# GpSimd start-up of the mixture phase: constant set-up and the per-row inverse standard deviation

A Trainium2 kernel in raw Bass, reviewed for correctness before it was run.

## The reference

~~~python
import numpy as np
import jax
import jax.numpy as jnp
def _softmax(x, axis=-1):
    return jax.nn.softmax(x, axis=axis)
def _gelu(x):
    return jax.nn.gelu(x, approximate=True)
def _silu(x):
    return jax.nn.silu(x)
def _sigmoid(x):
    return jax.nn.sigmoid(x)
def _layernorm(x, axis=-1, eps=1e-05):
    m = jnp.mean(x, axis=axis, keepdims=True)
    v = jnp.var(x, axis=axis, keepdims=True)
    return (x - m) / jnp.sqrt(v + eps)
def _scatter_add(tgt, idx, src, axis=0):
    return tgt.at[idx].add(src)
def _segment_sum(src, seg, n):
    return jax.ops.segment_sum(src, seg, n)
kernel_name = 'mk_sandwich_d1_jaxref_r4_ad9cb4'
def setup_inputs(seed: int=0):
    np.random.seed(seed)
    _w = jnp.asarray
    def _L0_attn_setup():
        import jax, jax.numpy as jnp
        import numpy as np
        D_MODEL, N_HEADS = (256, 16)
        D_H = D_MODEL // N_HEADS
        D_HR = D_H // 2
        D_LATENT = 64
        THETA = 10000.0
        def rope(x, theta=THETA):
            S, d = (x.shape[-2], x.shape[-1])
            inv = theta ** (-jnp.arange(0, d, 2, dtype=jnp.float32) / d)
            ang = jnp.arange(S, dtype=jnp.float32)[:, None] * inv
            cos, sin = (jnp.cos(ang), jnp.sin(ang))
            x1, x2 = (x[..., 0::2], x[..., 1::2])
            r1 = x1 * cos - x2 * sin
            r2 = x1 * sin + x2 * cos
            return jnp.stack([r1, r2], axis=-1).reshape(x.shape)
        key = jax.random.key(seed)
        ks = jax.random.split(key, 9)
        s = lambda fan_in: 1.0 / np.sqrt(fan_in)
        return {'x': jax.random.normal(ks[0], (4, 512, D_MODEL), jnp.float32), 'W_DQ': jax.random.normal(ks[1], (D_MODEL, D_LATENT), jnp.float32) * s(D_MODEL), 'W_UQ': jax.random.normal(ks[2], (D_LATENT, N_HEADS * D_H), jnp.float32) * s(D_LATENT), 'W_QR': jax.random.normal(ks[3], (D_LATENT, N_HEADS * D_HR), jnp.float32) * s(D_LATENT), 'W_DKV': jax.random.normal(ks[4], (D_MODEL, D_LATENT), jnp.float32) * s(D_MODEL), 'W_UK': jax.random.normal(ks[5], (D_LATENT, N_HEADS * D_H), jnp.float32) * s(D_LATENT), 'W_UV': jax.random.normal(ks[6], (D_LATENT, N_HEADS * D_H), jnp.float32) * s(D_LATENT), 'W_KR': jax.random.normal(ks[7], (D_MODEL, D_HR), jnp.float32) * s(D_MODEL), 'W_O': jax.random.normal(ks[8], (N_HEADS * D_H, D_MODEL), jnp.float32) * s(N_HEADS * D_H)}
    _L0_attn_in = _L0_attn_setup()
    def _L0_ffn_setup():
        import jax, jax.numpy as jnp
        import numpy as np
        B, N, D = (4, 1024, 256)
        E, K, H, ITERS = (8, 2, 64, 2)
        DT = 0.1
        C = 2 * D
        def _gelu(x):
            return jax.nn.gelu(x, approximate=False)
        def _inl(ctrl, xs, vs, mu):
            a, b, g = jnp.split(ctrl, 3, axis=-1)
            v_next = jax.nn.sigmoid(a) * vs - jax.nn.softplus(b) * (xs - mu)
            x_next = xs + DT * jax.nn.sigmoid(g) * v_next
            return (x_next, v_next)
        def _experts(ctx, idx, w1, b1, w2, b2):
            out = jnp.zeros((ctx.shape[0], w2.shape[2]), ctx.dtype)
            for e in range(E):
                h = _gelu(ctx @ w1[e] + b1[e])
                o = h @ w2[e] + b2[e]
                out = out + jnp.where((idx == e)[:, None], o, jnp.float32(0))
            return out
        def _forward(x, integration_weight, mu, router_w1, router_b1, router_w2, router_b2, halt_w1, halt_b1, halt_w2, halt_b2, expert_w1, expert_b1, expert_w2, expert_b2, shared_w1, shared_b1, shared_w2, shared_b2, shared_weight, refine_w1, refine_b1, refine_w2, refine_b2):
            b, n, d = x.shape
            xf = x.reshape(b * n, d)
            logits = _gelu(xf @ router_w1 + router_b1) @ router_w2 + router_b2
            probs = jax.nn.softmax(logits, axis=-1)
            topk_p, topk_i = jax.lax.top_k(probs, K)
            topk_p = topk_p / jnp.sum(topk_p, axis=-1, keepdims=True)
            flat_idx = topk_i.reshape(-1)
            flat_w = topk_p.reshape(-1, 1)
            v = jnp.zeros_like(xf)
            integrated = xf
            for _ in range(ITERS):
                ctx = jnp.concatenate([integrated, v], axis=-1)
                shared_ctrl = _gelu(ctx @ shared_w1 + shared_b1) @ shared_w2 + shared_b2
                x_sh, v_sh = _inl(shared_ctrl, integrated, v, mu)
                sw = jax.nn.sigmoid(shared_weight)
                ctx_e = jnp.repeat(ctx, K, axis=0)
                x_e = jnp.repeat(integrated, K, axis=0)
                v_e = jnp.repeat(v, K, axis=0)
                ctrl = _experts(ctx_e, flat_idx, expert_w1, expert_b1, expert_w2, expert_b2)
                x_r, v_r = _inl(ctrl, x_e, v_e, mu)
                x_r = (x_r * flat_w).reshape(-1, K, d).sum(axis=1)
                v_r = (v_r * flat_w).reshape(-1, K, d).sum(axis=1)
                x_next = sw * x_sh + (1.0 - sw) * x_r
                v_next = sw * v_sh + (1.0 - sw) * v_r
                halt = jax.nn.sigmoid(_gelu(integrated @ halt_w1 + halt_b1) @ halt_w2 + halt_b2)
                integrated = integrated + halt * (x_next - integrated)
                v = v + halt * (v_next - v)
            refined = _gelu(integrated @ refine_w1 + refine_b1) @ refine_w2 + refine_b2
            out = xf + integration_weight * refined
            return out.reshape(b, n, d)
        key = jax.random.key(seed)
        ks = jax.random.split(key, 12)
        rn = lambda k, s, sc=0.02: jax.random.normal(k, s, dtype=jnp.float32) * sc
        z = lambda s: jnp.zeros(s, jnp.float32)
        return {'x': jax.random.normal(ks[0], (B, N, D), dtype=jnp.float32), 'integration_weight': jnp.full((D,), 0.5, jnp.float32), 'mu': z((D,)), 'router_w1': rn(ks[1], (D, D // 4)), 'router_b1': z((D // 4,)), 'router_w2': rn(ks[2], (D // 4, E)), 'router_b2': z((E,)), 'halt_w1': rn(ks[3], (D, D // 4)), 'halt_b1': z((D // 4,)), 'halt_w2': rn(ks[4], (D // 4, 1)), 'halt_b2': z((1,)), 'expert_w1': rn(ks[5], (E, C, H)), 'expert_b1': z((E, H)), 'expert_w2': rn(ks[6], (E, H, 3 * D)), 'expert_b2': z((E, 3 * D)), 'shared_w1': rn(ks[7], (C, H)), 'shared_b1': z((H,)), 'shared_w2': rn(ks[8], (H, 3 * D)), 'shared_b2': z((3 * D,)), 'shared_weight': jnp.float32(0.5), 'refine_w1': rn(ks[9], (D, 2 * D)), 'refine_b1': z((2 * D,)), 'refine_w2': rn(ks[10], (2 * D, D)), 'refine_b2': z((D,))}
    _L0_ffn_in = _L0_ffn_setup()
    _d = {'L0_attn_x': _L0_attn_in['x'], 'L0_attn_W_DQ': _L0_attn_in['W_DQ'], 'L0_attn_W_UQ': _L0_attn_in['W_UQ'], 'L0_attn_W_QR': _L0_attn_in['W_QR'], 'L0_attn_W_DKV': _L0_attn_in['W_DKV'], 'L0_attn_W_UK': _L0_attn_in['W_UK'], 'L0_attn_W_UV': _L0_attn_in['W_UV'], 'L0_attn_W_KR': _L0_attn_in['W_KR'], 'L0_attn_W_O': _L0_attn_in['W_O'], 'L0_ffn_integration_weight': _L0_ffn_in['integration_weight'], 'L0_ffn_mu': _L0_ffn_in['mu'], 'L0_ffn_router_w1': _L0_ffn_in['router_w1'], 'L0_ffn_router_b1': _L0_ffn_in['router_b1'], 'L0_ffn_router_w2': _L0_ffn_in['router_w2'], 'L0_ffn_router_b2': _L0_ffn_in['router_b2'], 'L0_ffn_halt_w1': _L0_ffn_in['halt_w1'], 'L0_ffn_halt_b1': _L0_ffn_in['halt_b1'], 'L0_ffn_halt_w2': _L0_ffn_in['halt_w2'], 'L0_ffn_halt_b2': _L0_ffn_in['halt_b2'], 'L0_ffn_expert_w1': _L0_ffn_in['expert_w1'], 'L0_ffn_expert_b1': _L0_ffn_in['expert_b1'], 'L0_ffn_expert_w2': _L0_ffn_in['expert_w2'], 'L0_ffn_expert_b2': _L0_ffn_in['expert_b2'], 'L0_ffn_shared_w1': _L0_ffn_in['shared_w1'], 'L0_ffn_shared_b1': _L0_ffn_in['shared_b1'], 'L0_ffn_shared_w2': _L0_ffn_in['shared_w2'], 'L0_ffn_shared_b2': _L0_ffn_in['shared_b2'], 'L0_ffn_shared_weight': _L0_ffn_in['shared_weight'], 'L0_ffn_refine_w1': _L0_ffn_in['refine_w1'], 'L0_ffn_refine_b1': _L0_ffn_in['refine_b1'], 'L0_ffn_refine_w2': _L0_ffn_in['refine_w2'], 'L0_ffn_refine_b2': _L0_ffn_in['refine_b2']}
    _x0 = _d['L0_attn_x']
    _d['L0_attn_x'] = jax.random.normal(jax.random.fold_in(jax.random.key(seed), 1), (8, 1024, 256), dtype=_x0.dtype)
    del _x0
    return _d
def reference(L0_attn_x, L0_attn_W_DQ, L0_attn_W_UQ, L0_attn_W_QR, L0_attn_W_DKV, L0_attn_W_UK, L0_attn_W_UV, L0_attn_W_KR, L0_attn_W_O, L0_ffn_integration_weight, L0_ffn_mu, L0_ffn_router_w1, L0_ffn_router_b1, L0_ffn_router_w2, L0_ffn_router_b2, L0_ffn_halt_w1, L0_ffn_halt_b1, L0_ffn_halt_w2, L0_ffn_halt_b2, L0_ffn_expert_w1, L0_ffn_expert_b1, L0_ffn_expert_w2, L0_ffn_expert_b2, L0_ffn_shared_w1, L0_ffn_shared_b1, L0_ffn_shared_w2, L0_ffn_shared_b2, L0_ffn_shared_weight, L0_ffn_refine_w1, L0_ffn_refine_b1, L0_ffn_refine_w2, L0_ffn_refine_b2):
    def _L0_attn_ref(x, W_DQ, W_UQ, W_QR, W_DKV, W_UK, W_UV, W_KR, W_O):
        import jax, jax.numpy as jnp
        import numpy as np
        D_MODEL, N_HEADS = (256, 16)
        D_H = D_MODEL // N_HEADS
        D_HR = D_H // 2
        D_LATENT = 64
        THETA = 10000.0
        def rope(x, theta=THETA):
            S, d = (x.shape[-2], x.shape[-1])
            inv = theta ** (-jnp.arange(0, d, 2, dtype=jnp.float32) / d)
            ang = jnp.arange(S, dtype=jnp.float32)[:, None] * inv
            cos, sin = (jnp.cos(ang), jnp.sin(ang))
            x1, x2 = (x[..., 0::2], x[..., 1::2])
            r1 = x1 * cos - x2 * sin
            r2 = x1 * sin + x2 * cos
            return jnp.stack([r1, r2], axis=-1).reshape(x.shape)
        B, S, _ = x.shape
        d_qk = D_H + D_HR
        c_q = x @ W_DQ
        Qc = (c_q @ W_UQ).reshape(B, S, N_HEADS, D_H).transpose(0, 2, 1, 3)
        Qr = (c_q @ W_QR).reshape(B, S, N_HEADS, D_HR).transpose(0, 2, 1, 3)
        Qr = rope(Qr)
        c_kv = x @ W_DKV
        Kc = (c_kv @ W_UK).reshape(B, S, N_HEADS, D_H).transpose(0, 2, 1, 3)
        Kr = rope((x @ W_KR)[:, None, :, :])
        Kr = jnp.broadcast_to(Kr, (B, N_HEADS, S, D_HR))
        V = (c_kv @ W_UV).reshape(B, S, N_HEADS, D_H).transpose(0, 2, 1, 3)
        Q = jnp.concatenate([Qc, Qr], axis=-1)
        K = jnp.concatenate([Kc, Kr], axis=-1)
        scores = jnp.einsum('bhqd,bhkd->bhqk', Q, K)
        scores = jnp.clip(scores, -80.0, 80.0)
        causal = jnp.tril(jnp.ones((S, S), dtype=bool))
        scores = jnp.where(causal, scores, -jnp.inf)
        weights = jax.nn.softmax(scores / jnp.sqrt(jnp.float32(d_qk)), axis=-1)
        attn = jnp.einsum('bhqk,bhkd->bhqd', weights, V)
        attn = attn.transpose(0, 2, 1, 3).reshape(B, S, N_HEADS * D_H)
        return attn @ W_O
    def _L0_ffn_ref(x, integration_weight, mu, router_w1, router_b1, router_w2, router_b2, halt_w1, halt_b1, halt_w2, halt_b2, expert_w1, expert_b1, expert_w2, expert_b2, shared_w1, shared_b1, shared_w2, shared_b2, shared_weight, refine_w1, refine_b1, refine_w2, refine_b2):
        import jax, jax.numpy as jnp
        import numpy as np
        B, N, D = (4, 1024, 256)
        E, K, H, ITERS = (8, 2, 64, 2)
        DT = 0.1
        C = 2 * D
        def _gelu(x):
            return jax.nn.gelu(x, approximate=False)
        def _inl(ctrl, xs, vs, mu):
            a, b, g = jnp.split(ctrl, 3, axis=-1)
            v_next = jax.nn.sigmoid(a) * vs - jax.nn.softplus(b) * (xs - mu)
            x_next = xs + DT * jax.nn.sigmoid(g) * v_next
            return (x_next, v_next)
        def _experts(ctx, idx, w1, b1, w2, b2):
            out = jnp.zeros((ctx.shape[0], w2.shape[2]), ctx.dtype)
            for e in range(E):
                h = _gelu(ctx @ w1[e] + b1[e])
                o = h @ w2[e] + b2[e]
                out = out + jnp.where((idx == e)[:, None], o, jnp.float32(0))
            return out
        def _forward(x, integration_weight, mu, router_w1, router_b1, router_w2, router_b2, halt_w1, halt_b1, halt_w2, halt_b2, expert_w1, expert_b1, expert_w2, expert_b2, shared_w1, shared_b1, shared_w2, shared_b2, shared_weight, refine_w1, refine_b1, refine_w2, refine_b2):
            b, n, d = x.shape
            xf = x.reshape(b * n, d)
            logits = _gelu(xf @ router_w1 + router_b1) @ router_w2 + router_b2
            probs = jax.nn.softmax(logits, axis=-1)
            topk_p, topk_i = jax.lax.top_k(probs, K)
            topk_p = topk_p / jnp.sum(topk_p, axis=-1, keepdims=True)
            flat_idx = topk_i.reshape(-1)
            flat_w = topk_p.reshape(-1, 1)
            v = jnp.zeros_like(xf)
            integrated = xf
            for _ in range(ITERS):
                ctx = jnp.concatenate([integrated, v], axis=-1)
                shared_ctrl = _gelu(ctx @ shared_w1 + shared_b1) @ shared_w2 + shared_b2
                x_sh, v_sh = _inl(shared_ctrl, integrated, v, mu)
                sw = jax.nn.sigmoid(shared_weight)
                ctx_e = jnp.repeat(ctx, K, axis=0)
                x_e = jnp.repeat(integrated, K, axis=0)
                v_e = jnp.repeat(v, K, axis=0)
                ctrl = _experts(ctx_e, flat_idx, expert_w1, expert_b1, expert_w2, expert_b2)
                x_r, v_r = _inl(ctrl, x_e, v_e, mu)
                x_r = (x_r * flat_w).reshape(-1, K, d).sum(axis=1)
                v_r = (v_r * flat_w).reshape(-1, K, d).sum(axis=1)
                x_next = sw * x_sh + (1.0 - sw) * x_r
                v_next = sw * v_sh + (1.0 - sw) * v_r
                halt = jax.nn.sigmoid(_gelu(integrated @ halt_w1 + halt_b1) @ halt_w2 + halt_b2)
                integrated = integrated + halt * (x_next - integrated)
                v = v + halt * (v_next - v)
            refined = _gelu(integrated @ refine_w1 + refine_b1) @ refine_w2 + refine_b2
            out = xf + integration_weight * refined
            return out.reshape(b, n, d)
        return _forward(x, integration_weight, mu, router_w1, router_b1, router_w2, router_b2, halt_w1, halt_b1, halt_w2, halt_b2, expert_w1, expert_b1, expert_w2, expert_b2, shared_w1, shared_b1, shared_w2, shared_b2, shared_weight, refine_w1, refine_b1, refine_w2, refine_b2)
    x = L0_attn_x
    x = x + _layernorm(_L0_attn_ref(_layernorm(x, axis=-1), L0_attn_W_DQ, L0_attn_W_UQ, L0_attn_W_QR, L0_attn_W_DKV, L0_attn_W_UK, L0_attn_W_UV, L0_attn_W_KR, L0_attn_W_O), axis=-1)
    x = x + _layernorm(_L0_ffn_ref(_layernorm(x, axis=-1), L0_ffn_integration_weight, L0_ffn_mu, L0_ffn_router_w1, L0_ffn_router_b1, L0_ffn_router_w2, L0_ffn_router_b2, L0_ffn_halt_w1, L0_ffn_halt_b1, L0_ffn_halt_w2, L0_ffn_halt_b2, L0_ffn_expert_w1, L0_ffn_expert_b1, L0_ffn_expert_w2, L0_ffn_expert_b2, L0_ffn_shared_w1, L0_ffn_shared_b1, L0_ffn_shared_w2, L0_ffn_shared_b2, L0_ffn_shared_weight, L0_ffn_refine_w1, L0_ffn_refine_b1, L0_ffn_refine_w2, L0_ffn_refine_b2), axis=-1)
    return x
_drawn_inputs = setup_inputs
def setup_inputs(seed=0):
    import zlib
    import numpy as np
    out = dict(_drawn_inputs(seed))
    spreads = {'L0_ffn_integration_weight': (0.5, 0.6),
     'L0_ffn_mu': (0.0, 2.0),
     'L0_ffn_router_b1': (0.0, 2.0),
     'L0_ffn_router_b2': (0.0, 2.0),
     'L0_ffn_halt_b1': (0.0, 2.0),
     'L0_ffn_expert_b1': (0.0, 2.0),
     'L0_ffn_expert_b2': (0.0, 2.0),
     'L0_ffn_shared_b1': (0.0, 2.0),
     'L0_ffn_shared_b2': (0.0, 2.0),
     'L0_ffn_refine_b1': (0.0, 0.8),
     'L0_ffn_refine_b2': (0.0, 0.377)}
    factors = {'L0_ffn_router_w1': 51.346,
     'L0_ffn_router_w2': 37.448,
     'L0_ffn_halt_w1': 8.0,
     'L0_ffn_halt_w2': 8.0,
     'L0_ffn_expert_w1': 43.178,
     'L0_ffn_expert_w2': 36.894,
     'L0_ffn_shared_w1': 25.025,
     'L0_ffn_shared_w2': 8.0,
     'L0_ffn_refine_w1': 3.594,
     'L0_ffn_refine_w2': 3.34}
    for name, (base, spread) in spreads.items():
        noise = np.random.default_rng([zlib.crc32(name.encode()), seed]).standard_normal(out[name].shape)
        drawn = base * np.exp(spread * noise) if base else spread * noise
        out[name] = jnp.asarray(drawn.astype(out[name].dtype))
    for name, factor in factors.items():
        out[name] = (out[name] * factor).astype(out[name].dtype)
    return out
~~~

## The kernel before

This version failed with a data race:

~~~text
RaceCondition: Single-core race (core 0)
READ(half_neg_f) without proper synchronization with prior op WRITE(half_neg_f) which is Pool instruction #152, but this READ is only synchronized with Pool instructions through #150.
Prior Instruction I-12735 :  PL Memset out=[dt.float32@half_neg_f_set:[[4, 128], [1, 4]]] mode=Const constant=3204448256  update:S[f_cleared]++1
Current Instruction I-12737 :  PL TensorTensor wait:S[f_stats_ready]>=1 out=[dt.float32@row_scale_set+64:[[128, 128], [1, 4]]] in=[dt.float32@veps_f_set:[[4, 128], [1, 4]], dt.float32@half_neg_f_set:[[4, 128], [1, 4]]] op=AluOpType.pow  update:S[f_rstd_ready]++1
~~~

Parts that the change does not touch are left out, as marked.

~~~python
from contextlib import ExitStack
import numpy as np
import concourse.bass as bass
from concourse import mybir
F32 = mybir.dt.float32
F32R = mybir.dt.float32r
F16 = mybir.dt.float16
BF16 = mybir.dt.bfloat16
F8 = mybir.dt.float8e4
ALU = mybir.AluOpType
ACT = mybir.ActivationFunctionType
P = 128
BATCH, SEQ, D = 8, 1024, 256
TOKENS = BATCH * SEQ
TILES = SEQ // P
HEADS, HEAD, ROPE_DIM = 16, 16, 8
GROUPS = HEADS // 4
CHUNKS = SEQ // 512
CLIP = 80.0
EPS = 1e-5
QK_UP = 16.0
PV_LAG = 3
PROB_SETS = 4
BLOCK = 512
BT = BLOCK // P
EXPERTS, HIDDEN = 8, 64
MC = EXPERTS * HIDDEN // P
HALF_STEP = 0.05
G3 = 3 * D
S_ROWS = 97
FULL = 3
EDGE, SHARED = 3, 4
# ... lines 33 to 38 left out
class Late:
    WIDTH = 14592
    def __init__(self, nc, ctx):
        def sb(name, shape, dt=F32):
            return ctx.enter_context(nc.sbuf_tensor(name, shape, dt))
# ... lines 44 to 63 left out
        self.x1_stored = ctx.enter_context(nc.semaphore("x1_stored"))
        self.split = ctx.enter_context(nc.semaphore("late_split"))
    SPLITS = 10
# ... lines 67 to 108 left out
def attention(nc, late, x_dram, consts_dram, w_dram, late_dram, x1_dram):
# ... lines 110 to 116 left out
    BLOCKS = 3
    K_ORDER, Q_ORDER = (0, 0, 1), (0, 1, 0)
    STACK_DMAS = 4 * BLOCKS
    SCRATCH_DMAS = 6
    steps = [(g, c, j) for g in range(GROUPS) for c in range(CHUNKS) for j in range(4 * c + 4)]
    STEPS = len(steps)
    ACCS = GROUPS * CHUNKS
    ALL_STEPS = BATCH * STEPS
    ALL_ACCS = BATCH * ACCS
# ... lines 126 to 128 left out
    PROJECTION = {3: ("XT", 0, 0), 4: ("XT", 0, 1), 7: ("KR", 0, 0), 8: ("LAT", 0, 0), 11: ("QR", 0, 0), 12: ("QR", 0, 1),
# ... lines 130 to 132 left out
    OUTPUT = {1: ("OT", 0, 0), 2: ("OT", 0, 1), 5: ("OR", 0, 0), 6: ("OR", 0, 1),
# ... lines 134 to 142 left out
    ON_ACT = ("XT", "LAT", "KH", "QH", "V", "OT", "OR")
    ON_DVE = ("XT", "LAT", "KR", "QR", "KH", "QH", "OT")
    act_value = {job: n + 1 for n, job in enumerate([job for job in jobs if job[0] in ON_ACT])}
    dve_value = {job: n + 1 for n, job in enumerate([job for job in jobs if job[0] in ON_DVE])}
    TICKS = range(-2 * STEPS, ALL_STEPS + STEPS)
    with ExitStack() as ctx:
        def sb(name, shape, dt=F32):
            return ctx.enter_context(nc.sbuf_tensor(name, shape, dt))
        def sem(name):
            return ctx.enter_context(nc.semaphore(name))
        psum = ctx.enter_context(nc.psum_tensor("psum_a", [P, 8, 512], F32))
        ACC_BANK, WORK_BANK = 4, 6
# ... lines 155 to 189 left out
        heads_dram = nc.dram_tensor("heads_scratch", (2, 2, 2, 2 * P, SEQ), F16, kind="Internal").ap()
        q_rope_dram = nc.dram_tensor("q_rope_scratch", (2, 2, P, SEQ), F16, kind="Internal").ap()
        k_rope_dram = nc.dram_tensor("k_rope_scratch", (2, 2, dr, SEQ), F16, kind="Internal").ap()
# ... lines 193 to 200 left out
        ident_in = sem("ident_in")
        cleared = sem("cleared")
        weights_ready = sem("weights_ready")
        acc_cleared = sem("acc_cleared")
# ... lines 205 to 234 left out
        N_WEIGHTS = 14
        POOL_STEPS_HALF = 5
        @block.sync
        def _(sp):
            sp.dma_start(x_in[:], x_v[0]).then_inc(x_loaded, 16)
            sp.dma_start(ident[:], consts_dram["ident"]).then_inc(ident_in, 16)
            for dst, src in ((raw_latent[:, :, 0:64], w_dram["W_DQ"].rearrange("(k p) n -> p k n", p=P)),
# ... lines 242 to 249 left out
                sp.dma_start(dst, src).then_inc(weights_in, 16)
            sp.wait_ge(cleared, 1)
            sp.dma_start(raw_kr[:, :, 0:dr], w_dram["W_KR"].rearrange("(k p) n -> p k n", p=P)).then_inc(weights_in, 16)
            def write_scratch(b, half):
# ... lines 254 to 312 left out
        def _(pool):
            pool.memset(raw_kr, 0.0)
            pool.memset(tri[:], exp_hi)
            pool.memset(half_neg[:], -0.5).then_inc(cleared, 1)
            pool.wait_ge(cleared, 1)
            pool.memset(v[:, :, :, :, dh:dh + 1], 1.0)
            pool.affine_select(out=tri[:], in_=tri[:], compare_op=ALU.is_ge, fill=0.0, base=0,
                               pattern=[[0, 4], [1, P]], channel_multiplier=-1).then_inc(cleared, 1)
            steps_made = [0]
            def then_wait(ins):
# ... lines 323 to 376 left out
        def _(act):
            def read_out(job):
# ... lines 379 to 396 left out
                if kind == "V":
                    if b >= 2:
                        act.wait_ge(pv_done, STEPS * (b - 1))
                    if b < 2:
                        act.wait_ge(cleared, 2)
                    t = 4 * half + 2 * i
                    dst = v[:, b % 2, t:t + 2, :, 0:dh]
# ... lines 404 to 628 left out
        def _(pe):
            pe.wait_ge(ident_in, 16)
            pe.wait_ge(weights_ready, 3)
            pe.wait_ge(cleared, 2)
            pe.wait_ge(acc_cleared, 1)
            def product(out, w_hi, w_lo, x_hi, x_lo, start, stop):
# ... lines 635 to 686 left out
                last.then_inc(job_done, 1)
            def scores(s, u):
                b, (g, c, j) = s // STEPS, steps[s % STEPS]
                q0 = 128 * max(0, j - 4 * c)
                if u == 0 and (c, j) == (0, 0):
                    pe.wait_ge(stacked[g], 16 * STACK_DMAS * (b + 1))
                if s >= 1:
                    pe.wait_ge(exp_done, 2 * (s - 1) + u + 1)
                for n in range(2 * u, 2 * u + 2):
                    h = 4 * g + n
                    last = pe.matmul(psum[:, n, q0:512], k_stack[:, h, 128 * j:128 * j + 128],
                                     q_stack[:, h, 512 * c + q0:512 * c + 512], start=True, stop=True)
                last.then_inc(scores_ready, 1)
            def weigh(s):
                b, (g, c, j) = s // STEPS, steps[s % STEPS]
                gci = b * ACCS + g * CHUNKS + c
                q0 = 128 * max(0, j - 4 * c)
                if s % STEPS == 0:
                    pe.wait_ge(act_evac, act_value[("V", b, 1, 1)])
                if j == 0 and gci >= 2:
                    pe.wait_ge(attn_ready, gci - 1)
                pe.wait_ge(clip_done, s + 1)
                for u in range(4):
                    last = pe.matmul(psum[32 * u:32 * u + dh + 1, ACC_BANK + gci % 2, q0:512], v[:, b % 2, j, 4 * g + u, :],
                                     probs[:, s % PROB_SETS, u, q0:512], start=(j == 0), stop=(j == 4 * c + 3))
                last.then_inc(pv_done, 1)
            def turn(gci):
                pe.wait_ge(acc_copied, gci + 1)
                for t in range(4):
                    last = pe.transpose(psum[:, ACC_BANK + gci % 2, 128 * t:128 * t + 128],
                                        acc_sb[:, gci % 2, 128 * t:128 * t + 128], ident[:])
                last.then_inc(acc_turned, 1)
            for tick in TICKS:
                if 0 <= tick < ALL_STEPS:
                    scores(tick, 0)
                if 0 <= tick - PV_LAG < ALL_STEPS:
                    weigh(tick - PV_LAG)
                if 0 <= tick < ALL_STEPS:
                    scores(tick, 1)
                for gci in range(ALL_ACCS):
                    if last_tick(gci) + PV_LAG + 1 == tick:
                        turn(gci)
                if tick in job_at:
                    run(job_at[tick])
def mixture(nc, late, x1_dram, xf_dram, row_scale):
    blk_v = x1_dram.rearrange("(i t p) d -> i p t d", p=P, t=BT)
    xf_v = xf_dram.rearrange("(i t p) d -> i p t d", p=P, t=BT)
    BLOCKS = TOKENS // BLOCK
    SLOTS = 3
    XS, MASKS = 4, 3
    mean, rstd = row_scale[:, 0], row_scale[:, 1]
    groups = [(0, 0)] + [g for k in range(BLOCKS - 1) for g in ((k + 1, 0), (k, 1))] + [(BLOCKS - 1, 1)]
    first_unit = {g: BT * i for i, g in enumerate(groups)}
    UNITS = BT * len(groups)
    def unit_of(n):
        return (*groups[n // BT], n % BT)
    def beside(gi):
        if gi == 0:
            return "first", 1
        if gi % 2 == 1:
            return ("second", gi // 2) if gi + 1 < len(groups) else ("none", 0)
        return ("first", gi // 2 + 1) if gi // 2 + 1 < BLOCKS else ("second", BLOCKS - 1)
    def hid_set(k, it):
        return 1 - it if (k, it) in ((0, 0), (BLOCKS - 1, 1)) else it
    def first_x(k):
        return [("XT", k, 0, 0), ("XT", k, 0, 1)]
    def first_layer(k):
        return [[("RT", k, 0, 0), ("H", k, 0, SHARED), ("LG", k, 0, 0), ("H", k, 0, EDGE)],
                [("HT", k, 0, 0), ("H", k, 0, 0), ("H", k, 0, 1), ("MT", k, 0, 0), ("SP", k, 0, 0)],
                [("SP", k, 0, 1), ("SP", k, 0, 3), ("H", k, 0, 2)] + [("SP", k, 0, i) for i in (5, 2, 7, 4, 9, 6, 8)]]
    def fills(gi):
        kind, k = beside(gi)
        if kind == "first":
            return [first_x(k)] + first_layer(k)
        if kind == "second":
            x_t = [("XT", k, 1, c) for c in range(4)]
            early = 2 if 0 < k < BLOCKS - 1 else 0
            return [x_t[:early], x_t[early:], [("H", k, 1, SHARED), ("H", k, 1, EDGE), ("H", k, 1, 0)],
                    [("HT", k, 1, 0), ("H", k, 1, 1), ("H", k, 1, 2)]]
        return [[], [], [], []]
    order = first_x(0) + sum(first_layer(0), []) + fills(0)[0]
    for gi in range(len(groups)):
        behind = fills(gi)[1:] + (fills(gi + 1)[0:1] if gi + 1 < len(groups) else [[]])
        for t in range(BT):
            order += [("slot", BT * gi + t, s) for s in range(SLOTS)] + behind[t]
    jobs = [item for item in order if item[0] != "slot"]
    number = {job: n for n, job in enumerate(jobs)}
    def on_act(job):
        return job[0] in ("XT", "RT", "H", "LG", "HT") or job[0] == "SP" and job[3] % 2 == 0
    def on_dve(job):
        return job[0] in ("XT", "MT") or job[0] == "SP" and job[3] % 2 == 1
    act_value = {job: n + 1 for n, job in enumerate([job for job in jobs if on_act(job)])}
    dve_value = {job: n + 1 for n, job in enumerate([job for job in jobs if on_dve(job)])}
    hidden = [job for job in jobs if job[0] == "H" and job[3] != SHARED]
    GELS = 3
    gel_turn = {job: n for n, job in enumerate(hidden)}
    lower_value, made = {}, 0
    for job in hidden:
        made += 2 if job[3] == EDGE else 1
        lower_value[job] = made
    shared = [job for job in jobs if job[0] == "H" and job[3] == SHARED]
    shared_turn = {job: n for n, job in enumerate(shared)}
    with ExitStack() as ctx:
        def sb(name, shape, dt=F32):
            return ctx.enter_context(nc.sbuf_tensor(name, shape, dt))
        def sem(name):
            return ctx.enter_context(nc.semaphore(name))
        psum = ctx.enter_context(nc.psum_tensor("psum_f", [P, 8, 512], F32))
        B_BANK, AG_BANK = 3, 5
        soft_psum = psum[:, B_BANK:B_BANK + 2, :].rearrange("p a n -> p (a n)")
        ident, w1, w2, w2y, w2z, ws2, wr1 = late.ident, late.w1, late.w2, late.w2y, late.w2z, late.ws2, late.wr1
        b1, br1, wr2, br2 = late.b1, late.br1, late.wr2, late.br2
        halt_w2, halt_b2, mu, mu_col, share = late.halt_w2, late.halt_b2, late.mu, late.mu_col, late.share
        spread_w, lower_no = late.spread_w, late.lower_no
        soft_b = sb("soft_b", [P, 2, SLOTS, D])
        half_neg = sb("half_neg_f", [P, BT])
        one_gelu = sb("one_gelu", [P, 2])
        xs = sb("xs", [P, XS, BT, D])
        vs = sb("vs", [P, 2, BT, D])
        masks = sb("masks", [P, MASKS, 2, 5, BLOCK], F8)
        mask_cols = sb("mask_cols", [P, BLOCK], BF16)
        hid = sb("hid", [P, 2, 2, 5, BLOCK], F32R)
        shid = sb("shid", [P, 2, 2, BLOCK], F32R)
        ctx_t = sb("ctx_t", [P, 2, 4, BLOCK], F32R)
        gel = sb("gel", [P, GELS + 1, BLOCK])
        picked = sb("picked", [P, 2, 2, 2, 4, P], F32R)
        gates = sb("gates", [P, 2, SLOTS, 2 * D])
        terms = sb("terms", [P, SLOTS, 2, D])
        router_h = sb("router_h", [HIDDEN, BLOCK])
        onehot = sb("onehot", [P, BT, P])
        alpha = sb("alpha", [P, 2, BT, SLOTS])
        coef = sb("coef", [P, 2, 2, BT, SLOTS])
        gap = sb("gap", [P, 2, BT])
        haltv = sb("haltv", [P, 2, 2, BT])
        stats = sb("stats_f", [P, BT, 6])
        moments = sb("moments_f", [P, 3, BT])
        veps = sb("veps_f", [P, BT])
        lg_in = sb("lg_in", [P, BT, EXPERTS])
        lg = sb("lg", [P, BT, EXPERTS])
        above = sb("above", [P, BT, EXPERTS, EXPERTS])
        level = sb("level", [P, BT, EXPERTS, EXPERTS])
        rank = sb("rank", [P, BT, EXPERTS])
        chosen = sb("chosen", [P, BT, EXPERTS])
        earlier = sb("earlier", [P, BT, EXPERTS])
        cleared = sem("f_cleared")
        split_step = sem("f_split_step")
        weights_ready = sem("f_weights_ready")
        share_tanh = sem("f_share_tanh")
        x_loaded = [sem(f"f_x_loaded{q}") for q in range(XS)]
        mu_part = sem("f_mu_part")
        xf_stored = [sem(f"f_xf_stored{q}") for q in range(XS)]
        stats_ready = sem("f_stats_ready")
        rstd_ready = sem("f_rstd_ready")
        xn_ready = sem("f_xn_ready")
        job_done = sem("f_job_done")
        act_read = sem("f_act_read")
        dve_read = sem("f_dve_read")
        dve_step = sem("f_dve_step")
        lower_made = sem("f_lower_made")
        shared_lower_made = sem("f_shared_lower_made")
        onehot_ready = sem("f_onehot_ready")
        gap_ready = sem("f_gap_ready")
        gap_tanh = sem("f_gap_tanh")
        upper_picked = sem("f_upper_picked")
        lower_picked = sem("f_lower_picked")
        slot_done = sem("f_slot_done")
        gate_read = sem("f_gate_read")
        b_read = sem("f_b_read")
        unit_done = sem("f_unit_done")
        def bank(job):
            return psum[:, number[job] % 3, :]
        def job_ready(eng, job):
            eng.wait_ge(job_done, number[job] + 1)
        def act_took(eng, job):
            eng.wait_ge(act_read, act_value[job])
        def dve_took(eng, job):
            eng.wait_ge(dve_read, dve_value[job])
        def bank_read(eng, job):
            (dve_took if on_dve(job) else act_took)(eng, job)
        def tile_of(t):
            return slice(P * t, P * t + P)
        block = ctx.enter_context(nc.Block())
        @block.sync
        def _(sp):
            sp.wait_ge(late.x1_stored, 16 * XS)
            for k in range(XS):
                sp.dma_start(xs[:, k], blk_v[k]).then_inc(x_loaded[k], 16)
            sp.wait_ge(late.x1_stored, 16 * BLOCKS)
            for k in range(BLOCKS):
                sp.wait_ge(unit_done, first_unit[k, 1] + BT)
                sp.dma_start(xf_v[k], xs[:, k % XS]).then_inc(xf_stored[k % XS], 16)
                if k + XS < BLOCKS:
                    sp.wait_ge(xf_stored[k % XS], 16 * (k // XS + 1))
                    sp.dma_start(xs[:, k % XS], blk_v[k + XS]).then_inc(x_loaded[k % XS], 16)
            for q in range(XS):
                sp.wait_ge(xf_stored[q], 16 * len(range(q, BLOCKS, XS)))
        @block.gpsimd
        def _(pool):
            pool.memset(one_gelu[:], 0.0)
            pool.memset(half_neg[:], -0.5).then_inc(cleared, 1)
            def x_scale(k):
                pool.wait_ge(stats_ready, k + 1)
                pool.tensor_tensor(rstd[:, k], veps[:], half_neg[:], ALU.pow).then_inc(rstd_ready, 1)
            def lower_parts(job):
                _, k, it, m = job
                act_took(pool, job)
                up, low, g = hid[:, hid_set(k, it), 0], hid[:, hid_set(k, it), 1], gel[:, gel_turn[job] % GELS]
                if m == EDGE:
                    pool.tensor_tensor(low[0:64, 4], g[0:64], up[0:64, 0].bitcast(F32), ALU.subtract).then_inc(lower_made, 1)
                    pool.wait_ge(lower_made, lower_value[job] - 1)
                    pool.tensor_tensor(low[64:128, 0], g[64:128], up[64:128, 4].bitcast(F32), ALU.subtract).then_inc(lower_made, 1)
                    pool.wait_ge(lower_made, lower_value[job])
                else:
                    pool.tensor_tensor(low[:, 1 + m], g, up[:, 1 + m].bitcast(F32), ALU.subtract).then_inc(lower_made, 1)
            x_scale(0)
            pool.wait_ge(weights_ready, 1)
            for m in (EDGE, *range(FULL)):
                lower_parts(("H", 0, 0, m))
            x_scale(1)
            for n in range(UNITS):
                gi, t = divmod(n, BT)
                kind, k = beside(gi)
                hidden_jobs = [job for job in fills(gi)[1 + t] if job in gel_turn] if t < BT - 1 else []
                if t == 3 and kind == "first" and k + 1 < BLOCKS:
                    x_scale(k + 1)
                for job in hidden_jobs:
                    lower_parts(job)
        @block.scalar
        def _(act):
            act.wait_ge(cleared, 1)
            act.wait_ge(late.split, late.SPLITS)
            act.activation(share[:, 1:2], share[:, 0:1], ACT.Tanh, scale=0.5).then_inc(share_tanh, 1)
            act.wait_ge(weights_ready, 1)
            def read_out(job):
                kind, k, it, i = job
                src = bank(job)
                job_ready(act, job)
                if kind == "XT":
                    act.activation(ctx_t[:, 0, i], src, ACT.Copy, scale=-1.0 if i < 2 else 1.0).then_inc(act_read, 1)
                if kind == "RT":
                    act.activation(router_h[:], src[0:HIDDEN], ACT.Gelu, bias=br1[:]).then_inc(act_read, 1)
                if kind == "LG":
                    if k > 0:
                        act.wait_ge(onehot_ready, k)
                    act.activation(lg_in[:], src[:, 0:BT * EXPERTS].rearrange("p (t e) -> p t e", t=BT), ACT.Copy).then_inc(act_read, 1)
                if kind == "HT":
                    act.activation(haltv[:, hid_set(k, it), 0], src[:, 0:BT], ACT.Tanh, bias=halt_b2[:], scale=0.5).then_inc(act_read, 1)
                if kind == "SP":
                    s, place = divmod(i, 5)
                    act.activation(masks[:, k % MASKS, s, place], src, ACT.Copy, saturate=False).then_inc(act_read, 1)
                if kind == "H" and i == SHARED:
                    turn = shared_turn[job]
                    if turn > 0:
                        act.wait_ge(shared_lower_made, turn)
                    b = b1[:, SHARED:SHARED + 1]
                    act.activation(gel[:, GELS], src, ACT.Gelu, bias=b)
                    act.activation(shid[0:64, hid_set(k, it), 1], src[0:64], ACT.Gelu, bias=b[0:64])
                    act.activation(shid[0:64, hid_set(k, it), 0], src[0:64], ACT.Gelu, bias=b[0:64]).then_inc(act_read, 1)
                if kind == "H" and i != SHARED:
                    turn = gel_turn[job]
                    if turn >= GELS:
                        act.wait_ge(lower_made, lower_value[hidden[turn - GELS]])
                    b = b1[:, i:i + 1]
                    up, low = hid[:, hid_set(k, it), 0], hid[:, hid_set(k, it), 1]
                    act.activation(gel[:, turn % GELS], src, ACT.Gelu, bias=b)
                    if i == EDGE:
                        act.activation(up[0:64, 0], src[0:64], ACT.Gelu, bias=b[0:64])
                        act.activation(low[64:128, 4], src[0:64], ACT.Gelu, bias=b[0:64])
                        act.activation(low[0:64, 0], src[64:128], ACT.Gelu, bias=b[64:128])
                        act.activation(up[64:128, 4], src[64:128], ACT.Gelu, bias=b[64:128]).then_inc(act_read, 1)
                    else:
                        act.activation(up[:, 1 + i], src, ACT.Gelu, bias=b).then_inc(act_read, 1)
            def gate(n, s):
                it = unit_of(n)[1]
                first = D if it == 0 else 0
                if s == 0 and n >= 2:
                    act.wait_ge(unit_done, n - 1)
                act.wait_ge(slot_done, SLOTS * n + s + 1)
                act.activation(gates[:, n % 2, s, first:2 * D], psum[:, AG_BANK + s, first:2 * D], ACT.Tanh,
                               scale=0.5).then_inc(gate_read, 1)
            def softplus(n, slots):
                act.wait_ge(slot_done, SLOTS * n + slots.stop)
                if n == 0:
                    act.wait_ge(late.x1_stored, 16 * BLOCKS)
                src = soft_psum[:, slots.start * D:slots.stop * D]
                act.activation(soft_b[:, n % 2, slots], src.rearrange("p (s n) -> p s n", n=D), ACT.Softplus).then_inc(b_read, 1)
            for item in order:
                if item[0] == "slot":
                    _, n, s = item
                    if s == 0:
                        gate(n, 0)
                    if s == 1:
                        gate(n, 1)
                        softplus(n, slice(0, 2))
                    if s == 2:
                        softplus(n, slice(2, 3))
                        act.activation(one_gelu[:, 1:2], one_gelu[:, 0:1], ACT.Gelu)
                        gate(n, 2)
                elif on_act(item):
                    read_out(item)
                if item[0] == "MT":
                    k = item[1]
                    act.wait_ge(gap_ready, k + 1)
                    act.activation(gap[:, 1], gap[:, 0], ACT.Tanh, scale=0.5).then_inc(gap_tanh, 1)
        @block.vector
        def _(dve):
            dve.wait_ge(late.split, late.SPLITS)
            split = [0]
            def after(ins):
                split[0] += 1
                ins.then_inc(split_step, 1)
                dve.wait_ge(split_step, split[0])
            dve.memset(onehot[:], 0.0)
            after(dve.memset(terms[:], 0.0))
            zeros = terms[:].rearrange("p s a n -> p (s a n)")[:, 0:BLOCK]
            for q in range(2):
                dve.tensor_scalar(shid[64:128, q, 1], zeros[64:128], 1.0, None, ALU.add)
                dve.tensor_scalar(hid[64:128, q, 0, 0], zeros[64:128], 1.0, None, ALU.add)
                dve.tensor_scalar(hid[0:64, q, 0, 4], zeros[0:64], 1.0, None, ALU.add)
            def first_values():
                dve.wait_ge(share_tanh, 1)
                dve.tensor_scalar(share[:, 2:3], share[:, 1:2], -0.25, 0.25, ALU.mult, ALU.add)
                dve.tensor_scalar(share[:, 3:4], share[:, 1:2], 0.25, -0.25, ALU.mult, ALU.add)
                for q in range(2):
                    last = dve.tensor_scalar(alpha[:, q, :, 0], share[:, 1:2].to_broadcast([P, BT]), 0.5, 0.5, ALU.mult, ALU.add)
                after(last)
                dve.wait_ge(mu_part, 1)
                dve.tensor_tensor(b1[:], b1[:], psum[:, 0, 0:5], ALU.add)
                after(dve.tensor_tensor(br1[:], br1[:], psum[0:HIDDEN, 0, 5:6], ALU.add))
                dve.sem_inc(weights_ready, 2)
            steps_made = [0]
            def then_wait(ins):
                steps_made[0] += 1
                ins.then_inc(dve_step, 1)
                dve.wait_ge(dve_step, steps_made[0])
            def x_row_stats(k):
                dve.wait_ge(x_loaded[k % XS], 16 * (k // XS + 1))
                for t in range(BT):
                    last = dve.bn_stats(stats[:, t, :], xs[:, k % XS, t, :])
                then_wait(last)
                dve.tensor_tensor(moments[:, 0], stats[:, :, 1], stats[:, :, 4], ALU.add)
                dve.tensor_tensor(moments[:, 1], stats[:, :, 1], stats[:, :, 4], ALU.subtract)
                then_wait(dve.tensor_tensor(moments[:, 2], stats[:, :, 2], stats[:, :, 5], ALU.add))
                dve.tensor_scalar(mean[:, k], moments[:, 0], 0.5, None, ALU.mult)
                dve.tensor_scalar(moments[:, 2], moments[:, 2], 1.0 / D, EPS, ALU.mult, ALU.add)
                then_wait(dve.tensor_tensor(moments[:, 1], moments[:, 1], moments[:, 1], ALU.mult))
                dve.scalar_tensor_tensor(out=veps[:], in0=moments[:, 1], scalar=0.25, in1=moments[:, 2],
                                         op0=ALU.mult, op1=ALU.add).then_inc(stats_ready, 1)
            def x_normalize(k):
                dve.wait_ge(rstd_ready, k + 1)
                for t in range(BT):
                    last = dve.tensor_scalar(xs[:, k % XS, t, :], xs[:, k % XS, t, :], mean[:, k, t:t + 1], rstd[:, k, t:t + 1],
                                             ALU.subtract, ALU.mult)
                then_wait(last)
                dve.tensor_tensor(xs[:, k % XS], mu[:].unsqueeze(1).to_broadcast([P, BT, D]), xs[:, k % XS],
                                  ALU.subtract).then_inc(xn_ready, 1)
            def x_lower(k, it, c):
                job = ("XT", k, it, c)
                act_took(dve, job)
                dve.scalar_tensor_tensor(out=ctx_t[:, 1, c], in0=bank(job), scalar=-1.0 if c < 2 else 1.0,
                                         in1=ctx_t[:, 0, c].bitcast(F32), op0=ALU.mult, op1=ALU.subtract).then_inc(dve_read, 1)
            def shared_lower(k, it):
                act_took(dve, ("H", k, it, SHARED))
                dve.tensor_tensor(shid[64:128, hid_set(k, it), 0], gel[0:64, GELS], shid[0:64, hid_set(k, it), 0].bitcast(F32),
                                  ALU.subtract).then_inc(shared_lower_made, 1)
            def route(k):
                act_took(dve, ("LG", k, 0, 0))
                other = lg[:].unsqueeze(2).to_broadcast([P, BT, EXPERTS, EXPERTS])
                own = lg[:].unsqueeze(3).to_broadcast([P, BT, EXPERTS, EXPERTS])
                before = lower_no[:].unsqueeze(1).to_broadcast([P, BT, EXPERTS, EXPERTS])
                first, second = onehot[:, :, 0:EXPERTS], onehot[:, :, 64:64 + EXPERTS]
                then_wait(dve.tensor_tensor(lg[:], lg_in[:], br2[:].unsqueeze(1).to_broadcast([P, BT, EXPERTS]), ALU.add))
                dve.tensor_tensor(above[:], other, own, ALU.is_gt)
                then_wait(dve.tensor_tensor(level[:], other, own, ALU.is_ge))
                then_wait(dve.tensor_tensor(level[:], level[:], before, ALU.mult))
                then_wait(dve.tensor_tensor(above[:], above[:], level[:], ALU.max))
                then_wait(dve.tensor_reduce(rank[:], above[:], mybir.AxisListType.X, ALU.add))
                then_wait(dve.tensor_scalar(chosen[:], rank[:], 1.5, None, ALU.is_lt))
                then_wait(dve.tensor_tensor(level[:], chosen[:].unsqueeze(2).to_broadcast([P, BT, EXPERTS, EXPERTS]), before, ALU.mult))
                then_wait(dve.tensor_reduce(earlier[:], level[:], mybir.AxisListType.X, ALU.add))
                if k > 0:
                    job_ready(dve, ("MT", k - 1, 0, 0))
                dve.scalar_tensor_tensor(out=first, in0=earlier[:], scalar=0.0, in1=chosen[:], op0=ALU.is_equal, op1=ALU.mult)
                last = dve.scalar_tensor_tensor(out=second, in0=earlier[:], scalar=1.0, in1=chosen[:], op0=ALU.is_equal, op1=ALU.mult)
                last.then_inc(onehot_ready, 1)
                dve.wait_ge(onehot_ready, k + 1)
                then_wait(dve.tensor_tensor(rank[:], first, second, ALU.subtract))
                then_wait(dve.tensor_tensor(rank[:], rank[:], lg[:], ALU.mult))
                dve.tensor_reduce(gap[:, 0], rank[:], mybir.AxisListType.X, ALU.add).then_inc(gap_ready, 1)
            def expert_shares(k):
                dve.wait_ge(gap_tanh, k + 1)
                dve.tensor_scalar(alpha[:, k % 2, :, 1], gap[:, 1], share[:, 2:3], share[:, 2:3], ALU.mult, ALU.add)
                then_wait(dve.tensor_scalar(alpha[:, k % 2, :, 2], gap[:, 1], share[:, 3:4], share[:, 2:3], ALU.mult, ALU.add))
            def coefficients(k, it):
                act_took(dve, ("HT", k, it, 0))
                h, c = haltv[:, hid_set(k, it)], coef[:, hid_set(k, it)]
                then_wait(dve.tensor_scalar(h[:, 1], h[:, 0], 0.5, 0.5, ALU.mult, ALU.add))
                then_wait(dve.tensor_tensor(c[:, 0], alpha[:, k % 2], h[:, 1].unsqueeze(2).to_broadcast([P, BT, SLOTS]), ALU.mult))
                then_wait(dve.tensor_scalar(c[:, 1], c[:, 0], -0.5 * HALF_STEP, None, ALU.mult))
            def mask_columns(k):
                job = ("MT", k, 0, 0)
# ... lines 1088 to 1304 left out
def refine(nc, late, x1_dram, consts_dram, w_dram, xf_dram, row_scale, out_dram):
# ... lines 1306 to 1308 left out
    BLOCKS = TOKENS // BLOCK
    mean, rstd = row_scale[:, 0], row_scale[:, 1]
    BUFS, AHEAD = 6, 4
# ... lines 1312 to 1322 left out
    with ExitStack() as ctx:
        def sb(name, shape, dt=F32):
            return ctx.enter_context(nc.sbuf_tensor(name, shape, dt))
        def sem(name):
            return ctx.enter_context(nc.semaphore(name))
        psum = ctx.enter_context(nc.psum_tensor("psum_r", [P, 8, 512], F32))
# ... lines 1329 to 1350 left out
        shift = sb("shift_r", [P, BLOCKS, BT])
        cleared = sem("r_cleared")
        weights_in = sem("r_weights_in")
        split_step = sem("r_split_step")
# ... lines 1355 to 1375 left out
        W = w_dram
# ... lines 1377 to 1411 left out
        def _(pool):
            pool.memset(half_neg[:], -0.5).then_inc(cleared, 1)
            pool.wait_ge(cleared, 1)
            pool.wait_ge(weights_ready, 1)
            for k in range(BLOCKS + 3):
# ... lines 1417 to 1569 left out
def feed_forward(nc, late, x1_dram, consts_dram, w_dram, xf_dram, out_dram):
    with nc.sbuf_tensor("row_scale", [P, 2, TOKENS // BLOCK, BT], F32) as row_scale:
        mixture(nc, late, x1_dram, xf_dram, row_scale[:])
        refine(nc, late, x1_dram, consts_dram, w_dram, xf_dram, row_scale[:], out_dram)
def rope_tables():
# ... lines 1575 to 1580 left out
    return np.tile(cos, (HEADS, 1)).astype(np.float32) * up, np.tile(sin, (HEADS, 1)).astype(np.float32) * up
def kernel(**inputs):
# ... lines 1583 to 1586 left out
    def given(name, a):
        arrays[name + "_dram"] = np.ascontiguousarray(a)
        return nc.dram_tensor(name + "_dram", arrays[name + "_dram"].shape, F32, kind="ExternalInput").ap()
# ... lines 1590 to 1609 left out
    x1 = nc.dram_tensor("x1_scratch", (TOKENS, D), F32, kind="Internal").ap()
    xf = nc.dram_tensor("xf_scratch", (TOKENS, D), F32, kind="Internal").ap()
    out = nc.dram_tensor("out", (TOKENS, D), F32, kind="ExternalOutput").ap()
# ... lines 1613 to 1619 left out
~~~

## The change

The GpSimd program of the mixture phase fills two small constants, one of them the exponent -0.5, and then computes each block's `rstd` as `veps ** -0.5` with a `pow` TensorTensor. The revision makes GpSimd wait on `f_cleared`, which the `half_neg` memset raises on completion, before any later GpSimd work. The attention and refine phases already start this way.

~~~diff
--- before.py
+++ after.py
@@ -883,8 +883,9 @@
         @block.gpsimd
         def _(pool):
             pool.memset(one_gelu[:], 0.0)
             pool.memset(half_neg[:], -0.5).then_inc(cleared, 1)
+            pool.wait_ge(cleared, 1)
             def x_scale(k):
                 pool.wait_ge(stats_ready, k + 1)
                 pool.tensor_tensor(rstd[:, k], veps[:], half_neg[:], ALU.pow).then_inc(rstd_ready, 1)
             def lower_parts(job):
~~~

## The check

The check is the build for the chip, then a run in the instruction-level simulator with its race detector on. The run must end, and the outputs must be finite and agree with the reference within bounds. The ways it can end:

A. it passes
B. a data race: two accesses to the same memory (SBUF, PSUM or DRAM) that nothing orders, a PSUM bank conflict among them
C. a semaphore race: a wait that different increments can meet, or an increment or clear that is not ordered with a wait and can change what the wait sees
D. deadlock or hang: instructions wait on each other for ever, whether the build finds the cycle, the simulator stops, or the run times out
E. NaN or inf turns up in an output or on the way
F. wrong values: finite, but they differ from the reference by more than the check allows
G. a read of memory that was never written or still holds another tile's data, or an access out of bounds
H. the build refuses the kernel: no space, an operand or instruction that the hardware rules do not allow, or a check of the builder such as low-precision accumulation
I. the chip stops the program with an error

## The review, before the run

**The reported race.** `half_neg` has one writer, `pool.memset(half_neg[:], -0.5).then_inc(cleared, 1)`, and one visible reader, the `pow` in `x_scale`. The only wait ahead of that read was `stats_ready`, which DVE raises and which says nothing about a GpSimd memset. The Trainium skill's GPSIMD page says successive Pool instructions are not a barrier and that a wait on the producer's semaphore is the remedy. The new `pool.wait_ge(cleared, 1)` sits after the memset and before `x_scale(0)`, so it covers all 16 calls.

**Count on `cleared`.** One increment, two waiters (`act.wait_ge(cleared, 1)` and the new one), no clear visible. GpSimd waits on an increment it has already issued, so no cycle arises. Two waits in front of one instruction is the form refine uses.

**`one_gelu`.** It is written before `half_neg` on the same engine, and ACT waits for the later instruction's increment. Attention relies on the same rule: `tri` is filled, `half_neg` carries the increment, and `affine_select` reads `tri`. Safe.

**`veps`, one buffer.** DVE writes it and raises `stats_ready`; GpSimd waits for `k + 1`, reads, and raises `rstd_ready`; `x_normalize(k)` waits for `k + 1`. The next write is safe if `x_row_stats(k+1)` follows `x_normalize(k)` in DVE's order. The call sites are in the omitted lines. This is the nearest doubtful place.

**`x_scale` trips.** 0 and 1 come before the loop. At `t == 3` of groups whose `beside` is `first`, k runs from 1 to 15 at even `gi` 0 to 28, giving `x_scale(2)` to `x_scale(15)`. That makes 16 `rstd_ready` increments for 16 blocks.

**`mean`, `moments`, `stats`.** Each dependent DVE step is behind `then_wait`. `mean[:, k]` is written before the last `then_wait`, so `x_normalize` sees it.

**`lower_parts`.** `EDGE` gives two increments and the others one, matching `lower_value`. GpSimd takes block 0 as EDGE, 0, 1, 2, the order of `hidden`; later jobs all lie in `fills(gi)[1..3]`, reached by `t < BT - 1`. ACT reuses a `gel` slot only after `lower_made` reaches the value of `hidden[turn - GELS]`.

**`hid` sets.** Units of (0,0) use set 1 while first-layer block 1 fills set 0; (1,0) uses 0 while second-layer block 0 fills 1. At the end, (15,0) uses 0, second-layer 14 fills 1, (14,1) uses 1, second-layer 15 fills 0. No overlap.

**`gates` and `soft_b`.** These have two slots; `gate(n, 0)` waits for `unit_done >= n - 1`, so unit n-2 has finished. The first `soft_b` write also waits for every `x1_stored`, guarding memory reused from attention.

**ACT/DVE exchange.** `lg_in` is rewritten only after `onehot_ready >= k`; `gap` is guarded by `gap_ready` and `gap_tanh`. `weights_ready` is raised after `after(...)` has waited for the bias updates.

**PSUM.** Jobs rotate over banks 0 to 2, softplus uses 3 and 4, and gates use 5 to 7. The PE waits are omitted.

**Build, memory, numerics.** The earlier version already built and ran to the first `pow`, so space, operands and the set-up memsets were accepted. A wait changes no value. `veps` is a variance plus 1e-5, so the power is finite.

**Least trust.** The old run stopped at the first `x_scale`, so nothing in it shows the later mixture work or refine running clean. The omitted PE and DVE parts of mixture, especially DVE's order around `veps` and the `picked` buffers, could hold a second race. The visible synchronisation is consistent, and no further fault appears in it.

Chances: A 0.71, B 0.13, C 0.02, D 0.04, E 0.01, F 0.05, G 0.02, H 0.01, I 0.01.

Forecast: A

## The result

The version passed the check. It also gave the right result on a Trainium2 chip.

## Why

**The exponent constant.** The race report names both ends: the write is the `half_neg_f` memset, and the read is the `pow` that carries `wait:S[f_stats_ready]>=1`. That value fits the wait `pool.wait_ge(stats_ready, k + 1)` only at k = 0, so the read is `x_scale(0)`. The memset already raised `f_cleared`, but in the code shown only ACT waited for it. The new `pool.wait_ge(cleared, 1)` makes GpSimd wait for that increment too. In code order the memset comes first, then the wait, then `x_scale(0)`. The two versions differ by this one line; the earlier one failed on this pair and the later one passes, which decides the point.

**Why one line covers every later read.** `half_neg` has no second writer in the lines shown, and the wait precedes all calls of `x_scale`. In the lines shown, `x_scale(1)` also follows `pool.wait_ge(weights_ready, 1)`. DVE raises that semaphore after `dve.wait_ge(share_tanh, 1)`, and ACT raises `share_tanh` after its own wait on `cleared`. The first call had no such visible chain.

**Slips that would break it (not run).** A wait placed above the memset would hold GpSimd before the only visible increment, and the run would not end. A wait for 2 would never be met by one increment. A wait placed after `x_scale(0)` would leave the reported race as it was.

**The single `veps` buffer.** DVE writes it and raises `stats_ready`. GpSimd reads it after the wait and raises `rstd_ready`, and `x_normalize(k)` waits for that. The next write must come after that read. The order of DVE's calls is not printed, but the detector accepted it. Calling `x_row_stats(k + 1)` with no wait on `rstd_ready` for k before it, and nothing else that orders it after that read, would race (not run).

**`gel` slots.** ACT reuses one of three slots after `act.wait_ge(lower_made, lower_value[hidden[turn - GELS]])`. An `EDGE` job makes two increments, and `made += 2 if job[3] == EDGE else 1` counts two. Counting one would let ACT overwrite a slot before GpSimd had read it (not run).

**`hid` sets.** `hid_set` swaps the sets for (0, 0). Its units use set 1 while block 1's first layer, which `beside(0)` returns, fills set 0. Returning `it` alone would put both in set 0 (not run).

**Not settled.** The earlier run stopped at its first race, so it does not show how the code behind it runs; that rests on the later version's runs. The omitted DVE and PE lines were accepted by the run; they could not be checked by reading. The report says the read was synchronised with Pool only through #150; why `stats_ready` carried nothing later depends on DVE's call order, which is not printed. No chip run of the earlier version is shown, so whether it would have given wrong values there is open.

## On a chip

A simulator pass leaves open how the engines overlap in time on silicon: the Trainium skill's PSUM page says two engines on one bank and quadrant at once raise an error or return wrong data there. The reported chip run with the right result answers this for that run; no repeated runs are shown.

## The review in hindsight

The forecast of a pass was right. The deciding step was placing the new wait in code order: "after the memset and before `x_scale(0)`, so it covers all 16 calls", together with the check that GpSimd waits for an increment it has already issued, so no cycle arises. Counting 16 `x_scale` calls against 16 blocks closed the next risk.

One argument was stretched. The review cites the GPSIMD page for "successive Pool instructions are not a barrier". That page's warning concerns a read of partitions which a different core wrote. Here `half_neg` and the `pow` both cover all 128 partitions row by row, so each core reads what it wrote itself. The page therefore does not show a hazard on the chip for this pair; the ground for the wait is the detector's report, which was enough.

The review left `veps` and the unseen DVE and PE order as open risks instead of calling them safe, which matched what could be read.

## What to carry to other kernels

When a race report names a write and a read on the same engine, look for a wait on the write's own increment between the two; another engine's wait on that semaphore, or a wait on an unrelated semaphore, may leave the read unordered. When adding such a wait, place it after the increment in code order, match its value to the increments that must have completed, counting every engine that raises the semaphore, and check that it precedes every reader. A run that stops at its first race does not show that later code is free of races, so the remaining semaphores have to be counted as well.
